# A change to a kernel

A Trainium2 kernel in Tile for eight cores. Each change is traced through the code before it is run; then its result is given, and at the end why.

## The inputs

From the reference program:

~~~python
kernel_name = 'mk_prb_d1_jaxref_r2_a3d7d2'
~~~

The reference program's inputs, by name, type and shape, before any split over the cores:

~~~text
L0_attn_x: bfloat16 [4, 2048, 512]
L0_attn_g: bfloat16 [512]
L0_attn_Wqkv: bfloat16 [512, 1536]
L0_attn_Wo: bfloat16 [512, 512]
L0_ffn_wg: bfloat16 [512, 128]
L0_ffn_we: bfloat16 [128, 512, 512]
~~~

## The kernel

This version passes the check below.

~~~python
import contextlib
import ml_dtypes
import numpy as np
import concourse.bass as bass
import concourse.tile as tile
from concourse import mybir
from concourse.libnrt import ArmIdentity, get_dma_mask_from_physical
F32 = mybir.dt.float32
BF = mybir.dt.bfloat16
F16 = mybir.dt.float16
I32 = mybir.dt.int32
U32 = mybir.dt.uint32
ALU = mybir.AluOpType
ACTF = mybir.ActivationFunctionType
AX = mybir.AxisListType
GROUPS = [list(range(8))]
SCALE = 1.0 / (32.0 ** 0.5)
SHIFT = 20.0
ZMAX = 1e30
RC = 192
ZROW = 16 * RC + 16384
def input_shard_spec():
    return {"L0_ffn_we": (("core_a", "core_b", "hbm"), None, None)}
def _consts():
    i = np.arange(128)
    h = np.zeros((128, 6, 128), np.float16)
    h[:, 0] = i[None, :]
    h[:, 1] = np.eye(128)
    h[:, 2] = i[None, :] > i[:, None]
    h[:, 3] = (i[None, :] > i[:, None]) & (i[None, :] // 8 == i[:, None] // 8)
    h[:, 4] = 1
    h[:, 5] = i[None, :] <= i[:, None]
    ir = np.zeros((16, 8, 32), np.float16)
    for r in range(8):
        ir[:, r, :16] = 1024 * r * np.eye(16)
        ir[:, r, 16:] = RC * r * np.eye(16)
    b = np.concatenate([np.eye(128), np.ones((128, 128))], 1).astype(ml_dtypes.bfloat16)
    tok = (i[:, None] + 128 * np.arange(8)[None, :]).astype(np.float32)
    m = np.repeat((i[None, :] < i[:, None]).astype(np.int8)[:, None, :], 4, 1)
    return h, ir, b, tok, m
def kernel(tc, ins, outs):
    nc = tc.nc
    xf = ins["L0_attn_x"].rearrange("b s d -> (b s) d")
    out = outs[0].rearrange("b s d -> (b s) d")
    g_d, wqkv_d, wo_d = ins["L0_attn_g"], ins["L0_attn_Wqkv"], ins["L0_attn_Wo"]
    wg_d, we_d = ins["L0_ffn_wg"], ins["L0_ffn_we"]
    pid = nc.partition_id()
    with tc.sbuf_pool(name="per", bufs=1) as per, \
         tc.sbuf_pool(name="wk", bufs=3) as wk, \
         tc.tile_pool(name="dr", bufs=1, space=bass.MemoryType.DRAM) as dr, \
         tc.psum_pool(name="psS", bufs=2) as psS, \
         tc.psum_pool(name="psT", bufs=1) as psT, \
         tc.psum_pool(name="psM", bufs=2) as psM, \
         tc.psum_pool(name="psO", bufs=1) as psO:
        def P(shape, dt, name):
            return per.tile(shape, dt, name=name, tag=name)
        wep_cm = tc.sbuf_pool(name="wep", bufs=6)
        wep = wep_cm.__enter__()
        wyb_cm = tc.sbuf_pool(name="wyb", bufs=1)
        wyb = wyb_cm.__enter__()
        ea_cm = tc.sbuf_pool(name="ea", bufs=1)
        ea = ea_cm.__enter__()
        def E(shape, dt, name):
            return ea.tile(shape, dt, name=name, tag=name)
        x9 = P([128, 9, 512], BF, "x9")
        warm = E([1, 1], F32, "warm")
        nc.vector.memset(warm[:], 0.0)
        nc.scalar.activation(out=warm[:], in_=warm[:], func=ACTF.Exp)
        wg = E([128, 4, 129], BF, "wg")
        nc.scalar.dma_start(out=wg[:, :, 0:128], in_=wg_d[:, :].rearrange("(c p) e -> p c e", p=128))
        h_np, ir_np, b_np, tok_np, m_np = _consts()
        cb = P([128, 256], BF, "cb")
        nc.scalar.dma_start(out=cb[:], in_=nc.inline_tensor(b_np, name="const_b")[:, :])
        pidu = P([128, 1], U32, "pidu")
        nc.gpsimd.dma_start(out=pidu[:], in_=nc.partition_id_tensor[:, :].to_broadcast([128, 1]))
        ch = P([128, 6, 128], F16, "ch")
        nc.gpsimd.dma_start(out=ch[:], in_=nc.inline_tensor(h_np, name="const_h")[:, :, :])
        tokL = P([128, 8], F32, "tokL")
        nc.gpsimd.dma_start(out=tokL[:], in_=nc.inline_tensor(tok_np, name="const_tok")[:, :])
        IR = E([16, 8, 32], F16, "IR")
        nc.gpsimd.dma_start(out=IR[:], in_=nc.inline_tensor(ir_np, name="const_ir")[:, :, :])
        msk = P([128, 4, 128], mybir.dt.int8, "msk")
        nc.gpsimd.dma_start(out=msk[:], in_=nc.inline_tensor(m_np, name="const_m")[:, :, :])
        for a, b in ((1, 3), (3, 5), (5, 7), (7, 9)):
            n = (b - a) * 128
            nc.sync.dma_start(
                out=x9[:, a:b, :],
                in_=xf[bass.ds(pid * 1024 + (a - 1) * 128, n), :].rearrange("(t p) d -> p t d", p=128))
        last = nc.sync.dma_start(out=x9[:, 0, :], in_=xf[bass.ds(((pid * 8 + 63) % 64) * 128, 128), :])
        gb = P([128, 4], BF, "gb")
        wqr = E([128, 4, 1536], BF, "wqr")
        wo = P([128, 4, 512], BF, "wo")
        with tc.issue_after(last.ins):
            with nc.allow_non_contiguous_dma(reason="512 gains, once"):
                nc.sync.dma_start(out=gb[:], in_=g_d[:].rearrange("(c p) -> p c", p=128))
            nc.sync.dma_start(out=wqr[:], in_=wqkv_d[:, :].rearrange("(c p) e -> p c e", p=128))
            lastw = nc.sync.dma_start(out=wo[:], in_=wo_d[:, :].rearrange("(c p) e -> p c e", p=128))
        zero = E([128, 512], BF, "zero")
        nc.gpsimd.memset(zero[:], 0.0)
        SBs = [dr.tile([8 * RC, 512], BF, name=f"SB{h}") for h in range(2)]
        wes = []
        def we_load(e, pool):
            we = pool.tile([128, 4, 512], BF, name="we", tag="we")
            with tc.issue_after(lastw.ins):
                d = nc.sync.dma_start(out=we[:], in_=we_d[e, :, :].rearrange("(c p) f -> p c f", p=128))
            wes.append(we)
            return d
        for e in range(6):
            lastwe = we_load(e, wep)
        zfs = [[], []]
        def zfill(h, lo_, hi_, after=None):
            z = nc.sync.dma_start(out=SBs[h][:].rearrange("(p k) d -> p k d", p=128)[:, lo_:hi_, :],
                                  in_=zero[:].unsqueeze(1).to_broadcast([128, hi_ - lo_, 512]))
            if after is not None:
                tc.add_manual_dep(z.ins, after.ins.name, mybir.DependencyInfo(mybir.DependencyClass.Sync, mybir.DependencyReason.DATA),
                                  reason="keep the DMA queues clear for the exchange")
            zfs[h].append(z)
        with tc.issue_after(lastwe.ins):
            zfill(0, 0, RC // 32)
        idb, onesb = cb[:, 0:128], cb[:, 128:256]
        iota, idh, up, bd, ones, lo = (ch[:, k, :] for k in range(6))
        nc.vector.memset(wg[:, :, 128:129], -1.0 / 512.0)
        csum = E([128, 128], F32, "csum")
        pcs = psM.tile([128, 128], F32, name="pcs", tag="mm")
        for c in range(4):
            nc.tensor.matmul(pcs[:], lhsT=onesb, rhs=wg[:, c, 0:128], start=c == 0, stop=c == 3)
        nc.vector.tensor_copy(out=csum[:], in_=pcs[:])
        lg = E([128, 8, 128], F32, "lg")
        mx = E([128, 8, 8], F32, "mx")
        ix = P([128, 8, 8], U32, "ix")
        ixf = P([128, 8, 2], F32, "ixf")
        M = E([128, 8, 2, 128], F16, "M")
        MT = E([128, 8, 2, 128], F16, "MT")
        MV = E([128, 8, 2, 2, 128], F16, "MV")
        negm = P([128, 9], F32, "negm")
        zrow = P([1, 512], BF, "zrow")
        nc.vector.memset(zrow[:], 0.0)
        rl = P([128, 8, 2], F32, "rl")
        pcn = psO.tile([1, 256], F32, name="pcn", tag="o")
        xts, pgs = [None] * 8, [None] * 2
        def tr(t):
            pt = psS.tile([128, 4, 128], BF, name="ptx", tag="s", padded_shape=[128, 16, 128])
            for c in range(4):
                nc.tensor.transpose(pt[:, c, :], x9[:, t + 1, c * 128:(c + 1) * 128], idb)
            xts[t] = wk.tile([128, 4, 128], BF, name="xt", tag="xt")
            xts.append(nc.scalar.copy(out=xts[t][:], in_=pt[:]))
        def top(a):
            lps = []
            for t in (a, a + 1):
                lp = psM.tile([128, 129], F32, name="lp", tag="mm")
                for c in range(4):
                    nc.tensor.matmul(lp[:], lhsT=xts[t][:, c, :], rhs=wg[:, c, :], start=c == 0, stop=c == 3)
                lps.append(lp)
            for t in (a, a + 1):
                nc.vector.scalar_tensor_tensor(out=lg[:, t, :], in0=csum[:], scalar=lps[t - a][:, 128:129], in1=lps[t - a][:, 0:128],
                                               op0=ALU.mult, op1=ALU.add)
                nc.vector.tensor_copy(out=negm[:, t + 1:t + 2], in_=lps[t - a][:, 128:129])
            for t in (a, a + 1):
                nc.vector.max(out=mx[:, t, :], in_=lg[:, t, :])
            for t in (a, a + 1):
                nc.vector.max_index(out=ix[:, t, :], in_max=mx[:, t, :], in_values=lg[:, t, :])
            nc.vector.tensor_copy(out=ixf[:, a:a + 2, :], in_=ix[:, a:a + 2, 0:2])
            for t in (a, a + 1):
                for c in range(2):
                    m = nc.vector.tensor_scalar(out=M[:, t, c, :], in0=iota, scalar1=ixf[:, t, c:c + 1], scalar2=None, op0=ALU.is_equal)
                    nc.gpsimd.tensor_scalar(out=MV[:, t, c, 0, :], in0=M[:, t, c, :], scalar1=tokL[:, t:t + 1], scalar2=None, op0=ALU.mult)
            return m
        def count(t):
            nc.tensor.matmul(pcn[:], lhsT=ones[:, 0:1], rhs=M[:, t].rearrange("p c e -> p (c e)"), start=t == 0, stop=t == 7)
        def rank(t):
            pr = psT.tile([128, 256], F32, name="pr", tag="tr")
            for j in range(t + 1):
                nc.tensor.matmul(pr[:], lhsT=up if j == t else ones, rhs=M[:, j].rearrange("p c e -> p (c e)"), start=j == 0, stop=j == t)
            for c in range(2):
                junk = wk.tile([128, 128], F16, name="junk", tag="junk")
                nc.vector.scalar_tensor_tensor(out=junk[:], in0=pr[:, c * 128:(c + 1) * 128], scalar=1.0, in1=M[:, t, c, :],
                                               op0=ALU.mult, op1=ALU.mult, accum_out=rl[:, t, c:c + 1])
        pmts = []
        def mtr(q):
            pm = psS.tile([128, 4, 128], F16, name="pmt", tag="s", padded_shape=[128, 16, 128])
            for k in range(4 * q, 4 * q + 4):
                nc.tensor.transpose(pm[:, k - 4 * q, :], M[:, k // 2, k % 2, :], idh)
            nc.scalar.copy(out=MT[:, 2 * q:2 * q + 2].rearrange("p t c e -> p (t c) e"), in_=pm[:])
        cnt = E([1, 258], F16, "cnt")
        nc.vector.memset(cnt[:, 256:258], 0.0)
        cnta = E([1, 8, 258], F16, "cnta")
        tot = E([1, 16], F32, "tot")
        wlt = E([1, 8, 4], F16, "wlt")
        pidf = P([128, 1], F32, "pidf")
        nc.vector.tensor_copy(out=pidf[:], in_=pidu[:])
        nc.vector.memset(wlt[:], 0.0)
        nc.vector.tensor_scalar(out=wlt[:, :, 0], in0=iota[0:1, 0:8], scalar1=pidf[0:1, :], scalar2=None, op0=ALU.is_lt)
        nc.vector.tensor_scalar(out=wlt[:, :, 3], in0=iota[0:1, 0:8], scalar1=pidf[0:1, :], scalar2=None, op0=ALU.is_lt)
        nc.vector.memset(wlt[:, :, 1], 1.0)
        nco = E([128, 3, 2], F16, "nco")
        nc.vector.memset(nco[:, 2, 0:1], 0.0)
        offs = E([128, 2], F16, "offs")
        pos = P([128, 16], F32, "pos")
        rlv = rl[:].rearrange("p t c -> p (t c)")
        with tc.manual_schedule(engines={mybir.EngineType.PE, mybir.EngineType.DVE}):
            tr(0)
            tr(1)
            for p in range(4):
                if p < 3:
                    tr(2 * p + 2)
                if p:
                    rank(2 * p - 2)
                if p < 3:
                    tr(2 * p + 3)
                lastm = top(2 * p)
                if p:
                    rank(2 * p - 1)
                    count(2 * p - 2)
                    count(2 * p - 1)
                if p > 1:
                    mtr(p - 2)
            count(6)
            count(7)
            lasta = nc.scalar.copy(out=cnt[:, 0:256], in_=pcn[:])
            nc.vector.tensor_reduce(out=tot[:], in_=pcn[:].rearrange("p (k o e) -> p o k e", k=2, o=16), axis=AX.XY, op=ALU.add)
            nc.vector.tensor_reduce(out=cnt[:, 256:257], in_=tot[:], axis=AX.X, op=ALU.max)
            pnc = psM.tile([128, 2], F32, name="pnc", tag="mm")
            for c in range(2):
                for t in range(8):
                    nc.tensor.matmul(pnc[:, c:c + 1], lhsT=M[:, t, c, :], rhs=ones[:, 0:1], start=t == 0, stop=t == 7)
            rank(6)
            mtr(2)
            nc.vector.tensor_copy(out=nco[:, 0, :], in_=pnc[:, 0:1].to_broadcast([128, 2]))
            nc.vector.tensor_copy(out=nco[:, 1, :], in_=pnc[:, 1:2].to_broadcast([128, 2]))
            nc.vector.tensor_copy(out=nco[:, 2, 1:2], in_=pnc[:, 0:1])
            rank(7)
            mtr(3)
            pof = psO.tile([128, 2], F32, name="pof", tag="o")
            nc.tensor.matmul(pof[:], lhsT=bd, rhs=nco[:, 0, :], start=True, stop=False)
            nc.tensor.matmul(pof[:], lhsT=bd, rhs=nco[:, 1, :], start=False, stop=False)
            nc.tensor.matmul(pof[:], lhsT=idh, rhs=nco[:, 2, :], start=False, stop=True)
            nc.vector.tensor_copy(out=offs[:], in_=pof[:])
            plo = psO.tile([128, 16], F32, name="plo", tag="o")
            for k in range(16):
                nc.tensor.matmul(plo[:, k:k + 1], lhsT=MT[:, k // 2, k % 2, :], rhs=offs[:, k % 2:k % 2 + 1], start=True, stop=True)
            nc.vector.scalar_tensor_tensor(out=pos[:], in0=plo[:], scalar=1.0, in1=rlv, op0=ALU.add, op1=ALU.add)
            far = E([128, 16], F32, "far")
            nc.vector.tensor_scalar(out=far[:], in0=pos[:], scalar1=float(RC), scalar2=16384.0, op0=ALU.is_gt, op1=ALU.mult)
            nc.vector.tensor_tensor(out=pos[:], in0=pos[:], in1=far[:], op=ALU.add)
            for k in range(0, 16, 2):
                nc.vector.tensor_scalar(out=MV[:, k // 2, 0, 1, :], in0=M[:, k // 2, 0, :], scalar1=pos[:, k:k + 1], scalar2=None, op0=ALU.mult)
                nc.scalar.activation(out=MV[:, k // 2, 1, 1, :], in_=M[:, k // 2, 1, :], func=ACTF.Copy, scale=pos[:, k + 1:k + 2])
        with tc.collective(replica_groups=GROUPS, shared_outs=[cnta[:]], sems=1) as cc:
            (rs,) = cc.sems
            inc = cc.remote_dma_broadcast_einops(cnta[:], cnt[:], remote_sem=rs, repeat="R p f -> S p R f")
            cc.wait_inc(rs, inc, acquire=[cnta[:]])
        pba = psO.tile([128, 2], F32, name="pba", tag="o")
        for r in range(8):
            nc.tensor.matmul(pba[:], lhsT=cnta[0:1, r, 0:128], rhs=wlt[0:1, r, 0:2], start=r == 0, stop=False)
        for r in range(8):
            nc.tensor.matmul(pba[:], lhsT=cnta[0:1, r, 128:256], rhs=wlt[0:1, r, 2:4], start=False, stop=r == 7)
        basec = E([128, 2], F16, "basec")
        bcopy = nc.vector.tensor_copy(out=basec[:], in_=pba[:])
        zfill(0, RC // 32, RC // 16, bcopy)
        zfill(1, 0, RC // 32, bcopy)
        plc = psO.tile([128, 16], F32, name="plc", tag="o")
        for k in range(16):
            nc.tensor.matmul(plc[:, k:k + 1], lhsT=MT[:, k // 2, k % 2, :], rhs=basec[:, k % 2:k % 2 + 1], start=True, stop=True)
        loc = P([128, 16], F32, "loc")
        nc.vector.tensor_tensor(out=loc[:], in0=plc[:], in1=rlv, op=ALU.add)
        pTa = psT.tile([128, 128], F32, name="pTa", tag="tr")
        pTb = psO.tile([128, 128], F32, name="pTb", tag="o")
        for k in range(16):
            oh = wk.tile([128, 128], F16, name="oh", tag="oh")
            nc.vector.tensor_scalar(out=oh[:], in0=iota, scalar1=loc[:, k:k + 1], scalar2=None, op0=ALU.is_equal)
            nc.tensor.matmul(pTa[:], lhsT=MV[:, k // 2, k % 2, 0, :], rhs=oh[:], start=k == 0, stop=k == 15)
            nc.tensor.matmul(pTb[:], lhsT=MV[:, k // 2, k % 2, 1, :], rhs=oh[:], start=k == 0, stop=k == 15)
        tb = E([128, 2, 128], F16, "tb")
        nc.scalar.copy(out=tb[:, 0, :], in_=pTa[:])
        tbcopy = nc.vector.tensor_copy(out=tb[:, 1, :], in_=pTb[:])
        tbr = E([16, 8, 256], F16, "tbr")
        with tc.collective(replica_groups=GROUPS, shared_outs=[tbr[:]], sems=1) as cc:
            (rs,) = cc.sems
            inc = cc.remote_dma_broadcast_einops(tbr[:], tb[:].rearrange("p a s -> p (a s)"), remote_sem=rs,
                                                 rearrange="R (S p) f -> S p R f")
            cc.wait_inc(rs, inc, acquire=[tbr[:]])
        occ = E([16, 8, 128], F16, "occ")
        ocmp = nc.vector.tensor_scalar(out=occ[:], in0=tbr[:, :, 128:256], scalar1=0.0, scalar2=None, op0=ALU.is_gt)
        pix = psO.tile([128, 32], F32, name="pix", tag="o")
        for r in range(8):
            nc.tensor.matmul(pix[:], lhsT=occ[:, r, :], rhs=IR[:, r, :], start=r == 0, stop=False)
            nc.tensor.matmul(pix[:, 0:16], lhsT=tbr[:, r, 0:128], rhs=idh[0:16, 0:16], start=False, stop=False)
            lastp = nc.tensor.matmul(pix[:, 16:32], lhsT=tbr[:, r, 128:256], rhs=idh[0:16, 0:16], start=False, stop=r == 7)
        idx = P([128, 16], I32, "idx")
        nc.vector.tensor_copy(out=idx[:], in_=pix[:, 0:16])
        dix = P([128, 16], I32, "dix")
        lastd = nc.vector.tensor_scalar(out=dix[:], in0=pix[:, 16:32], scalar1=-1.0, scalar2=None, op0=ALU.add)
        def rsq(o, v, eps, n):
            a = wk.tile([128, n], F32, name="rsa", tag="rsa")
            h = wk.tile([128, n], I32, name="rsh", tag="rsh")
            nc.vector.tensor_scalar(out=a[:], in0=v, scalar1=eps, scalar2=None, op0=ALU.add)
            nc.vector.tensor_scalar(out=h[:], in0=a[:].bitcast(I32), scalar1=1, scalar2=None, op0=ALU.arith_shift_right)
            nc.vector.tensor_scalar(out=o.bitcast(I32), in0=h[:], scalar1=-1.0, scalar2=float(0x5f3759df), op0=ALU.mult, op1=ALU.add)
            b = wk.tile([128, n], F32, name="rsb", tag="rsb")
            for _ in range(2):
                nc.vector.scalar_tensor_tensor(out=b[:], in0=o, scalar=-0.5, in1=o, op0=ALU.mult, op1=ALU.mult)
                nc.vector.tensor_tensor(out=b[:], in0=b[:], in1=a[:], op=ALU.mult)
                nc.vector.scalar_tensor_tensor(out=o, in0=b[:], scalar=1.5, in1=o, op0=ALU.add, op1=ALU.mult)
        mv = P([128, 9, 2], F32, "mv")
        rstd = P([128, 9], F32, "rstd")
        nmr = P([128, 9], F32, "nmr")
        ss = P([128, 9], F32, "ss")
        nms = P([128, 9], F32, "nms")
        tmp9 = P([128, 9], F32, "tmp9")
        ssq = P([128, 9], F32, "ssq")
        with tc.issue_after(xts[-1].ins):
            for i in range(1, 9):
                junk2 = wk.tile([128, 512], BF, name="junk2", tag="junk2", bufs=1)
                nc.scalar.activation(out=junk2[:], in_=x9[:, i, :], func=ACTF.Square, bias=negm[:, i:i + 1], accum_out=ssq[:, i:i + 1])
        with tc.issue_after(lastm.ins):
            st = wk.tile([128, 6], F32, name="st", tag="st")
            nc.vector.bn_stats(out=st[:], in_=x9[:, 0, :])
            nc.vector.bn_aggr(out=mv[:, 0, :], in_=st[:])
        va = mv[:, :, 1]
        nc.vector.tensor_scalar(out=mv[:, 1:9, 1], in0=ssq[:, 1:9], scalar1=1.0 / 512.0, scalar2=None, op0=ALU.mult)
        nc.vector.tensor_scalar(out=negm[:, 0:1], in0=mv[:, 0, 0:1], scalar1=-1.0, scalar2=None, op0=ALU.mult)
        rsq(rstd[:], va, 1e-5, 9)
        nc.vector.tensor_tensor(out=nmr[:], in0=negm[:], in1=rstd[:], op=ALU.mult)
        nc.vector.tensor_tensor(out=tmp9[:], in0=rstd[:], in1=rstd[:], op=ALU.mult)
        nc.vector.tensor_tensor(out=tmp9[:], in0=tmp9[:], in1=va, op=ALU.mult)
        rsq(ss[:], tmp9[:], 1e-6, 9)
        nc.vector.tensor_tensor(out=ss[:], in0=ss[:], in1=rstd[:], op=ALU.mult)
        nc.vector.tensor_tensor(out=nms[:], in0=negm[:], in1=ss[:], op=ALU.mult)
        gs = P([128, 4], F32, "gs")
        nc.vector.tensor_copy(out=gs[:], in_=gb[:])
        wq = P([128, 4, 1536], F16, "wq")
        for c in range(4):
            with tc.issue_after(lasta.ins):
                nc.scalar.activation(out=wq[:, c, :], in_=wqr[:, c, :], func=ACTF.Copy, scale=gs[:, c:c + 1])
        xaT = P([128, 4, 1152], F16, "xaT")
        for n, i in enumerate((1, 2, 3, 4, 5, 6, 7, 8, 0)):
            xa = wk.tile([128, 512], F16, name="xa", tag="xa")
            with tc.issue_after(lastd.ins) if n > 5 else contextlib.nullcontext():
                (nc.gpsimd if n in (3, 4, 5) else nc.vector).tensor_scalar(out=xa[:], in0=x9[:, i, :], scalar1=ss[:, i:i + 1],
                                                                           scalar2=nms[:, i:i + 1], op0=ALU.mult, op1=ALU.add)
            pxa = psS.tile([128, 4, 128], F16, name="pxa", tag="s", padded_shape=[128, 16, 128])
            with tc.issue_after(lastp.ins) if n > 2 else contextlib.nullcontext():
                for c in range(4):
                    nc.tensor.transpose(pxa[:, c, :], xa[:, c * 128:(c + 1) * 128], idh)
            nc.scalar.copy(out=xaT[:, :, i * 128:(i + 1) * 128], in_=pxa[:])
        tmax = E([1, 1], F32, "tmax")
        nc.vector.tensor_reduce(out=tmax[:], in_=cnta[:, :, 256:257].rearrange("p r o -> p (r o)"), axis=AX.X, op=ALU.max)
        fli = P([1, 1], I32, "fli")
        nc.vector.tensor_scalar(out=fli[:], in0=tmax[:], scalar1=float(RC), scalar2=None, op0=ALU.is_gt)
        tmh = E([1, 1], F16, "tmh")
        nc.vector.tensor_scalar(out=tmh[:], in0=tmax[:], scalar1=float(RC), scalar2=None, op0=ALU.is_gt)
        pfl = psO.tile([128, 1], F32, name="pfl", tag="o")
        nc.tensor.matmul(pfl[:], lhsT=ones[0:1, :], rhs=tmh[:], start=True, stop=True)
        flc = P([128, 1], F32, "flc")
        nc.vector.tensor_copy(out=flc[:], in_=pfl[:])
        own = P([128, 8, 2], U32, "own")
        nc.vector.tensor_scalar(out=own[:], in0=ix[:, :, 0:2], scalar1=4, scalar2=None, op0=ALU.logical_shift_right)
        half = P([128, 8, 2], U32, "half")
        nc.vector.tensor_scalar(out=half[:], in0=ix[:, :, 0:2], scalar1=3, scalar2=1, op0=ALU.logical_shift_right, op1=ALU.bitwise_and)
        rif = P([128, 16], F32, "rif")
        nc.vector.tensor_copy(out=rif[:], in_=own[:].rearrange("p t c -> p (t c)"))
        hfl = P([128, 16], F32, "hfl")
        nc.vector.tensor_copy(out=hfl[:], in_=half[:].rearrange("p t c -> p (t c)"))
        nc.vector.scalar_tensor_tensor(out=rif[:], in0=hfl[:], scalar=8.0, in1=rif[:], op0=ALU.mult, op1=ALU.add)
        nc.vector.scalar_tensor_tensor(out=rif[:], in0=rif[:], scalar=float(RC), in1=pos[:], op0=ALU.mult, op1=ALU.add)
        nc.vector.tensor_scalar(out=rif[:], in0=rif[:], scalar1=-1.0, scalar2=float(16 * RC - 1), op0=ALU.add, op1=ALU.min)
        cif = P([128, 16], F32, "cif")
        nc.vector.tensor_scalar(out=cif[:], in0=loc[:], scalar1=127.0, scalar2=float(16 * RC), op0=ALU.min, op1=ALU.add)
        nc.vector.scalar_tensor_tensor(out=cif[:], in0=ixf[:].rearrange("p t c -> p (t c)"), scalar=128.0, in1=cif[:], op0=ALU.mult, op1=ALU.add)
        nc.vector.tensor_tensor(out=cif[:], in0=cif[:], in1=rif[:], op=ALU.subtract)
        nc.vector.scalar_tensor_tensor(out=cif[:], in0=cif[:], scalar=flc[:], in1=rif[:], op0=ALU.mult, op1=ALU.add)
        nc.vector.tensor_scalar(out=hfl[:], in0=loc[:], scalar1=128.0, scalar2=None, op0=ALU.is_ge)
        nc.vector.tensor_scalar(out=rif[:], in0=cif[:], scalar1=-1.0, scalar2=float(ZROW), op0=ALU.mult, op1=ALU.add)
        nc.vector.tensor_tensor(out=rif[:], in0=rif[:], in1=hfl[:], op=ALU.mult)
        ci = P([128, 16], I32, "ci")
        nc.vector.tensor_tensor(out=ci[:], in0=cif[:], in1=rif[:], op=ALU.add)
        nrv = P([128, 8], F32, "nrv")
        nc.vector.tensor_tensor(out=nrv[:], in0=mx[:, :, 0], in1=rstd[:, 1:9], op=ALU.mult)
        nc.vector.tensor_scalar(out=nrv[:], in0=nrv[:], scalar1=-1.0, scalar2=None, op0=ALU.mult)
        Zg = P([128, 8], F32, "Zg")
        for t in range(8):
            ej = wk.tile([128, 128], F32, name="ej", tag="ej")
            nc.scalar.activation(out=ej[:], in_=lg[:, t, :], func=ACTF.Exp, bias=nrv[:, t:t + 1], scale=rstd[:, t + 1:t + 2],
                                 accum_out=Zg[:, t:t + 1])
        with tc.issue_after(lastd.ins):
            p2 = P([128, 8], F32, "p2")
            nc.vector.tensor_tensor(out=p2[:], in0=mx[:, :, 1], in1=rstd[:, 1:9], op=ALU.mult)
            nc.vector.tensor_tensor(out=p2[:], in0=p2[:], in1=nrv[:], op=ALU.add)
            nc.scalar.activation(out=p2[:], in_=p2[:], func=ACTF.Exp)
            p1 = P([128, 8], F32, "p1")
            nc.vector.reciprocal(out=p1[:], in_=Zg[:])
            nc.vector.tensor_tensor(out=p2[:], in0=p2[:], in1=p1[:], op=ALU.mult)
            den = P([128, 8], F32, "den")
            nc.vector.tensor_tensor(out=den[:], in0=p1[:], in1=p2[:], op=ALU.add)
            nc.vector.tensor_scalar(out=den[:], in0=den[:], scalar1=1.1920928955078125e-07, scalar2=None, op0=ALU.max)
            nc.vector.reciprocal(out=den[:], in_=den[:])
            gw = P([128, 8, 2], F32, "gw")
            nc.vector.tensor_tensor(out=gw[:, :, 0], in0=p1[:], in1=den[:], op=ALU.mult)
            nc.vector.tensor_tensor(out=gw[:, :, 1], in0=p2[:], in1=den[:], op=ALU.mult)
            nc.vector.scalar_tensor_tensor(out=gw[:].rearrange("p t c -> p (t c)"), in0=loc[:], scalar=128.0, in1=gw[:].rearrange("p t c -> p (t c)"),
                                           op0=ALU.is_lt, op1=ALU.mult)
            nc.vector.tensor_tensor(out=gw[:], in0=gw[:], in1=rstd[:, 1:9].unsqueeze(2).to_broadcast([128, 8, 2]), op=ALU.mult)
        rp9 = P([128, 9], F32, "rp9")
        nc.vector.tensor_scalar(out=rp9[:], in0=rstd[:], scalar1=1.0, scalar2=None, op0=ALU.add)
        ea_cm.__exit__(None, None, None)
        wep2_cm = tc.sbuf_pool(name="wep2", bufs=8)
        wep2 = wep2_cm.__enter__()
        GB = dr.tile([16 * RC + 16384 + 1, 512], BF, name="GB")
        nc.gpsimd.dma_start(out=GB[ZROW:ZROW + 1, :], in_=zrow[:])
        YB = wyb.tile([128, 16, 512], BF, name="YB", tag="YB")
        scat = []
        Xns = {}
        def gate(d, after):
            tc.add_manual_dep(d.ins, after.ins.name, mybir.DependencyInfo(mybir.DependencyClass.Sync, mybir.DependencyReason.DATA),
                              reason="order of the bulk loads")
        gate(we_load(6, wep2), tbcopy)
        gate(we_load(7, wep2), ocmp)
        gate(we_load(8, wep2), lastd)
        def rows(e):
            G = wk.tile([128, 512], BF, name="G", tag="G", bufs=6)
            nc.gpsimd.indirect_dma_start(out=G[:], out_offset=None, in_=xf[:, :], in_offset=bass.IndirectOffsetOnAxis(ap=idx[:, e:e + 1], axis=0))
            st = wk.tile([128, 6], F32, name="st", tag="st")
            m2 = wk.tile([128, 2], F32, name="m2", tag="m2")
            nc.vector.bn_stats(out=st[:], in_=G[:])
            nc.vector.bn_aggr(out=m2[:], in_=st[:])
            Xns[e] = wk.tile([128, 512], BF, name="Xn", tag="Xn", bufs=5)
            sub = nc.vector.tensor_scalar(out=Xns[e][:], in0=G[:], scalar1=m2[:, 0:1], scalar2=None, op0=ALU.subtract)
            if e + 9 < 16:
                gate(we_load(e + 9, wep2 if e < 5 else wep), sub)
            if e == 5:
                zfill(1, RC // 32, RC // 16, sub)
        e0 = 0
        for n in (2, 2, 4, 4, 4):
            for k in range(n):
                rows(e0 + k)
            for k in range(n):
                e = e0 + k
                we = wes[e]
                pt = (psO if e % 2 else psT).tile([128, 4, 128], BF, name="pt", tag="o" if e % 2 else "tr")
                for c in range(4):
                    nc.tensor.transpose(pt[:, c, :], Xns[e][:, c * 128:(c + 1) * 128], idb)
                XT = wk.tile([128, 4, 128], BF, name="XT", tag="XT")
                nc.scalar.copy(out=XT[:], in_=pt[:])
                py = psM.tile([128, 512], F32, name="py", tag="mm")
                for c in range(4):
                    nc.tensor.matmul(py[:], lhsT=XT[:, c, :], rhs=we[:, c, :], start=c == 0, stop=c == 3)
                nc.scalar.copy(out=YB[:, e, :], in_=py[:])
                sc = nc.gpsimd.indirect_dma_start(out=SBs[e // 8][:, :], out_offset=bass.IndirectOffsetOnAxis(ap=dix[:, e:e + 1], axis=0), in_=YB[:, e, :],
                                                  in_offset=None, bounds_check=8 * RC - 1, oob_is_err=False)
                for o in scat[e // 8 * 8:]:
                    tc.declare_no_dep(sc.ins, o.ins, reason="experts send disjoint rows")
                for z in zfs[e // 8]:
                    tc.add_manual_dep(sc.ins, z.ins.name, mybir.DependencyInfo(mybir.DependencyClass.Sync, mybir.DependencyReason.DATA), reason="zero fill first")
                scat.append(sc)
            e0 += n
            if e0 in (8, 16):
                h = e0 // 8 - 1
                with tc.collective(replica_groups=GROUPS, shared_outs=[GB[:]], sems=1) as cc:
                    (rs,) = cc.sems
                    inc = cc.remote_dma_broadcast_einops(GB[8 * RC * h:8 * RC * (h + 1), :].rearrange("(n r) d -> n (r d)", r=8),
                                                         SBs[h][:].rearrange("(n r) d -> n (r d)", r=8),
                                                         remote_sem=rs, rearrange="R (S i) n -> S (R i) n", exact_deps=True)
                    for o in scat[8 * h:]:
                        tc.add_manual_dep(cc.last_trigger.ins, o.ins.name, mybir.DependencyInfo(mybir.DependencyClass.Sync, mybir.DependencyReason.DATA),
                                          reason="all rows")
                    cc.wait_inc(rs, inc, acquire=[GB[:]])
        over = nc.gpsimd.value_load(fli[0:1, 0:1])
        with tc.If(over > 0):
            with tc.collective(replica_groups=GROUPS, shared_outs=[GB[:]], sems=1) as cc:
                (rs,) = cc.sems
                YD = GB[16 * RC:16 * RC + 16384, :].rearrange("(r e p) f -> r e p f", r=8, e=16)
                inc = 0
                for q in range(4):
                    inc += cc.remote_dma_broadcast_einops(YD[:, 4 * q:4 * q + 4].rearrange("r e p f -> p r e f"), YB[:, 4 * q:4 * q + 4, :],
                                                          remote_sem=rs, repeat="R p e f -> S p R e f", exact_deps=True)
                cc.wait_inc(rs, inc, acquire=[GB[:]])
        wep2_cm.__exit__(None, None, None)
        wyb_cm.__exit__(None, None, None)
        wep_cm.__exit__(None, None, None)
        par = P([128, 1], F32, "par")
        odd = P([128, 1], U32, "odd")
        nc.vector.tensor_scalar(out=odd[:], in0=pidu[:], scalar1=1, scalar2=None, op0=ALU.bitwise_and)
        nc.vector.tensor_copy(out=par[:], in_=odd[:])
        nc.vector.tensor_scalar(out=par[:], in0=par[:], scalar1=1.0, scalar2=1e30, op0=ALU.subtract, op1=ALU.mult)
        shf = P([128, 1], F32, "shf")
        nc.vector.memset(shf[:], -SHIFT)
        qT = P([128, 4, 1024], BF, "qT")
        kT = P([128, 4, 1152], BF, "kT")
        V = P([128, 9, 16, 33], BF, "V")
        nc.gpsimd.memset(V[:, :, :, 32:33], 1.0)
        def big():
            return psS.tile([128, 512], F32, name="pq", tag="s", padded_shape=[128, 1024])
        for (lo_, hi_) in ((128, 640), (640, 1152), (0, 128)):
            n = hi_ - lo_
            for hg in range(4):
                if lo_:
                    pq = big()
                    for c in range(4):
                        nc.tensor.matmul(pq[:], lhsT=wq[:, c, hg * 128:(hg + 1) * 128], rhs=xaT[:, c, lo_:hi_], start=c == 0, stop=c == 3)
                    nc.scalar.copy(out=qT[:, hg, lo_ - 128:hi_ - 128], in_=pq[:])
                pk = big()
                for c in range(4):
                    nc.tensor.matmul(pk[:, 0:n], lhsT=wq[:, c, 512 + hg * 128:512 + (hg + 1) * 128], rhs=xaT[:, c, lo_:hi_], start=c == 0, stop=c == 3)
                nc.vector.tensor_copy(out=kT[:, hg, lo_:hi_], in_=pk[:, 0:n])
        for i in range(9):
            pv = big()
            for c in range(4):
                nc.tensor.matmul(pv[:], lhsT=xaT[:, c, i * 128:(i + 1) * 128], rhs=wq[:, c, 1024:1536], start=c == 0, stop=c == 3)
            nc.scalar.copy(out=V[:, i, :, 0:32], in_=pv[:].rearrange("p (h d) -> p h d", h=16))
        dg = xaT[:].rearrange("p c q -> p (c q)")[:, 0:2048].bitcast(BF).rearrange("p (k q) -> p k q", k=16)
        for k in range(16):
            nc.vector.tensor_scalar(out=dg[:, k, :], in0=idb, scalar1=gw[:, k // 2, k % 2:k % 2 + 1], scalar2=None, op0=ALU.mult)
        oA = P([128, 8, 16, 32], BF, "oA")
        Zall = P([128, 16, 8], F32, "Zall")
        vds, sps, pes, pus, pos_ = {}, {}, {}, {}, {}
        def diff(t):
            vds[t] = wk.tile([128, 16, 33], BF, name="vd", tag="vd")
            nc.vector.tensor_tensor(out=vds[t][:], in0=V[:, t], in1=V[:, t + 1], op=ALU.subtract)
        def scores(n):
            t, u, w = n // 4, n // 2 % 2, n % 2
            sp = psS.tile([128, 2, 2, 2, 128], F32, name="sp", tag="s")
            sps[n] = sp
            for hh in range(2):
                hg = 2 * u + hh
                for pc_ in range(2):
                    k0 = (t + pc_) * 128
                    for r in range(2):
                        rr = slice(64 * w + 32 * r, 64 * w + 32 * r + 32)
                        nc.tensor.matmul(sp[:, r, hh, pc_, :], lhsT=kT[rr, hg, k0:k0 + 128], rhs=qT[rr, hg, t * 128:(t + 1) * 128],
                                         start=True, stop=True)
        def probs(n):
            sp = sps.pop(n)
            if n < 4:
                for r in range(2):
                    nc.vector.tensor_scalar(out=sp[:, r, :, 0], in0=sp[:, r, :, 0], scalar1=par[:], scalar2=None, op0=ALU.add)
            nc.vector.copy_predicated(out=sp[:, :, :, 1, :], mask=msk[:].rearrange("p (r h) q -> p r h q", r=2), data=sp[:, :, :, 0, :])
            pe = wk.tile([128, 2, 2, 128], BF, name="pe", tag="pe", bufs=4)
            nc.scalar.activation(out=pe[:], in_=sp[:, :, :, 1, :], func=ACTF.Exp, bias=shf[:], scale=SCALE)
            pu = wk.tile([128, 2, 2, 128], BF, name="pu", tag="pu", bufs=4)
            nc.gpsimd.affine_select(out=pu[:].rearrange("p r h q -> p (r h) q"), in_=pe[:].rearrange("p r h q -> p (r h) q"),
                                    pattern=[[0, 4], [-1, 128]], compare_op=ALU.is_gt, fill=0.0, base=0, channel_multiplier=1)
            pes[n], pus[n] = pe, pu
        def values(n):
            t, u, w = n // 4, n // 2 % 2, n % 2
            if w == 0:
                pos_[n // 2] = (psO if u else psT).tile([128, 8, 33], F32, name="po", tag="o" if u else "tr")
            po, pe, pu = pos_[n // 2], pes.pop(n), pus.pop(n)
            for hh in range(2):
                for r in range(2):
                    h = (2 * u + hh) * 4 + 2 * w + r
                    s = hh * 4 + 2 * w + r
                    nc.tensor.matmul(po[:, s, :], lhsT=pe[:, r, hh, :], rhs=V[:, t + 1, h, :], start=True, stop=False)
                    nc.tensor.matmul(po[:, s, :], lhsT=pu[:, r, hh, :], rhs=vds[t][:, h, :], start=False, stop=True)
            if w == 1:
                k = n // 2
                nc.vector.reciprocal(out=Zall[:, k, :], in_=po[:, :, 32])
                nc.vector.tensor_tensor(out=oA[:, t, 8 * u:8 * u + 8, :], in0=po[:, :, 0:32],
                                        in1=Zall[:, k, :].unsqueeze(2).to_broadcast([128, 8, 32]), op=ALU.mult)
        bigp_cm = tc.sbuf_pool(name="bigp", bufs=1)
        bigp = bigp_cm.__enter__()
        bigs = [bigp.tile([128, 8, 1, 512], BF, name=f"big{q}", tag=f"big{q}") for q in range(8)]
        fin = bigp.tile([128, 8, 512], BF, name="fin", tag="fin")
        phys = {ArmIdentity(k, n=128).logical: k for k in range(128)}
        is0 = pid == 0
        ys, pfs, Rs, oTs = [], {}, {}, {}
        def fetch(j):
            y = bigp.tile([128, 512], BF, name="y", tag="y", bufs=16)
            nc.gpsimd.indirect_dma_start(out=y[:], out_offset=None, in_=GB[:, :], in_offset=bass.IndirectOffsetOnAxis(ap=ci[:, j:j + 1], axis=0))
            ys.append(y)
        def resid(t):
            i = t + 1
            Rs[t] = wk.tile([128, 512], F32, name="R", tag="R")
            nc.scalar.activation(out=Rs[t][:], in_=x9[:, i, :], func=ACTF.Identity, scale=rp9[:, i:i + 1], bias=nmr[:, i:i + 1])
        def mix(t):
            pfs[t] = psM.tile([128, 512], F32, name="pf", tag="mm")
            for c in range(2):
                nc.tensor.matmul(pfs[t][:], lhsT=dg[:, 2 * t + c, :], rhs=ys[2 * t + c][:], start=c == 0, stop=False)
        def turn(t):
            pt = psM.tile([128, 4, 128], BF, name="pt", tag="mm", padded_shape=[128, 8, 128])
            for c in range(4):
                nc.tensor.transpose(pt[:, c, :], oA[:, t].rearrange("p h d -> p (h d)")[:, c * 128:(c + 1) * 128], idb)
            oTs[t] = wk.tile([128, 4, 128], BF, name="oT", tag="oT")
            nc.scalar.copy(out=oTs[t][:], in_=pt[:])
        def proj(t, cs):
            for c in cs:
                nc.tensor.matmul(pfs[t][:], lhsT=oTs[t][:, c, :], rhs=wo[:, c, :], start=False, stop=c == 3)
        def finish(t):
            nc.vector.tensor_tensor(out=fin[:, t, :], in0=pfs[t][:], in1=Rs[t][:], op=ALU.add)
        def combine(t):
            resid(t)
            mix(t)
            turn(t)
            proj(t, range(4))
            finish(t)
        zok = P([128, 128], BF, "zok")
        zct = P([128, 1], F32, "zct")
        zch = P([128, 1], BF, "zch")
        bad = P([1, 2], F16, "bad")
        bads = P([1, 8, 2], F16, "bads")
        def check_sums():
            zv = Zall[:].rearrange("p k s -> p (k s)")
            nc.vector.tensor_scalar(out=zok[:], in0=zv, scalar1=ZMAX, scalar2=None, op0=ALU.is_lt)
            nc.vector.scalar_tensor_tensor(out=zok[:], in0=zv, scalar=1.0 / ZMAX, in1=zok[:], op0=ALU.is_gt, op1=ALU.mult, accum_out=zct[:])
            nc.vector.tensor_copy(out=zch[:], in_=zct[:])
            pzb = psO.tile([1, 1], F32, name="pzb", tag="o")
            nc.tensor.matmul(pzb[:], lhsT=zch[:], rhs=onesb[:, 0:1], start=True, stop=True)
            nc.vector.tensor_scalar(out=bad[:], in0=pzb[:].to_broadcast([1, 2]), scalar1=16383.5, scalar2=None, op0=ALU.is_lt)
        def step(n):
            if n < 32:
                scores(n)
                probs(n)
            if 3 <= n < 35:
                values(n - 3)
            if n % 4 == 0 and n < 32:
                diff(n // 4)
            if n % 2 == 0 and n // 2 + 4 < 16:
                fetch(n // 2 + 4)
            t, k = (n - 7) // 4, (n - 7) % 4
            if 0 <= t < 8 and k == 0:
                turn(t)
                resid(t)
            if 0 <= t < 8 and k == 1:
                mix(t)
            if 0 <= t < 8 and k == 2:
                proj(t, (0, 1))
            if n == 36:
                check_sums()
            if 0 <= t < 8 and k == 3:
                proj(t, (2, 3))
                finish(t)
        for j in range(4):
            fetch(j)
        with tc.manual_schedule(engines={mybir.EngineType.PE, mybir.EngineType.DVE, mybir.EngineType.Activation,
                                         mybir.EngineType.Pool}):
            for n in range(39):
                step(n)
        def exact(t):
            wqf = wq[:].rearrange("p c e -> p (c e)")
            S = wqf[:, 0:2048].bitcast(F32).rearrange("p (h k) -> p h k", h=4)
            Pe = wqf[:, 2048:3072].bitcast(BF).rearrange("p (h k) -> p h k", h=4)
            PT = wqf[:, 3072:4096].bitcast(BF).rearrange("p (h k) -> p h k", h=8)
            for hg in range(4):
                for w in range(2):
                    ps = psS.tile([128, 2, 512], F32, name="ps", tag="s")
                    for r in range(2):
                        rr = slice(64 * w + 32 * r, 64 * w + 32 * r + 32)
                        nc.tensor.matmul(ps[:, r, 0:256], lhsT=qT[rr, hg, t * 128:(t + 1) * 128], rhs=kT[rr, hg, t * 128:(t + 2) * 128], start=True, stop=True)
                    nc.scalar.copy(out=S[:, 2 * w:2 * w + 2, :], in_=ps[:, :, 0:256])
                if t == 0:
                    nc.vector.tensor_scalar(out=S[:, :, 0:128], in0=S[:, :, 0:128], scalar1=par[:], scalar2=None, op0=ALU.add)
                nc.gpsimd.affine_select(out=S, in_=S, pattern=[[0, 4], [1, 256]], compare_op=ALU.is_gt, fill=-1e30, base=0, channel_multiplier=-1)
                nc.gpsimd.affine_select(out=S, in_=S, pattern=[[0, 4], [-1, 256]], compare_op=ALU.is_ge, fill=-1e30, base=128, channel_multiplier=1)
                sm = wk.tile([128, 4], F32, name="sm", tag="sm")
                nc.vector.tensor_reduce(out=sm[:], in_=S, axis=AX.X, op=ALU.max)
                nc.vector.tensor_tensor(out=S, in0=S, in1=sm[:].unsqueeze(2).to_broadcast([128, 4, 256]), op=ALU.subtract)
                nc.scalar.activation(out=Pe, in_=S, func=ACTF.Exp, scale=SCALE)
                pt = psT.tile([128, 8, 128], BF, name="ptp", tag="tr")
                for k in range(8):
                    nc.tensor.transpose(pt[:, k, :], Pe[:, k // 2, k % 2 * 128:k % 2 * 128 + 128], idb)
                nc.scalar.copy(out=PT, in_=pt[:])
                po = psO.tile([128, 4, 33], F32, name="pox", tag="o")
                for k in range(8):
                    nc.tensor.matmul(po[:, k // 2, :], lhsT=PT[:, k, :], rhs=V[:, t + k % 2, hg * 4 + k // 2, :], start=k % 2 == 0, stop=k % 2 == 1)
                nc.vector.reciprocal(out=sm[:], in_=po[:, :, 32])
                nc.vector.tensor_tensor(out=oA[:, t, 4 * hg:4 * hg + 4, :], in0=po[:, :, 0:32],
                                        in1=sm[:].unsqueeze(2).to_broadcast([128, 4, 32]), op=ALU.mult)
        NG, TG = 8, 1
        with tc.collective(replica_groups=GROUPS, shared_outs=[b[:] for b in bigs] + [bads[:]], sems=NG + 1) as cc:
            for q in range(NG):
                if q == NG - 1:
                    binc = cc.remote_dma_broadcast_einops(bads[:], bad[:], remote_sem=cc.sems[NG], repeat="R p f -> S p R f")
                for arm in tc.SwitchCoreId([mybir.EngineType.Pool], n=128):
                    r = arm.logical % 8
                    dst = phys[arm.logical - r]
                    msk_ = get_dma_mask_from_physical(int(arm), dst)
                    cc.remote_dma(bigs[q][:, r], fin[:, q * TG:(q + 1) * TG, :], remote_sem=cc.sems[q],
                                  pid=ArmIdentity(dst, n=128).pa.pnc, routing_id=arm.pa.rid, dma_engine_mask=msk_)
                    if r == 0:
                        tot = sum(bin(get_dma_mask_from_physical(phys[arm.logical + j], int(arm))).count("1") for j in range(8))
                        cc.wait_inc(cc.sems[q], tot, acquire=[bigs[q][:]])
            cc.wait_inc(cc.sems[NG], binc, acquire=[bads[:]])
        def store(only):
            for q in range(NG):
                for r in range(8):
                    nc.sync.dma_start(out=out[r * 1024 + q * 128:r * 1024 + (q + 1) * 128, :].rearrange("(t p) d -> p t d", p=128), in_=bigs[q][:, r],
                                      cond=only)
        store(is0)
        redo = P([1, 1], I32, "redo")
        nc.vector.tensor_reduce(out=redo[:], in_=bads[:].rearrange("p r o -> p (r o)"), axis=AX.X, op=ALU.max)
        anybad = nc.values_load(redo[0:1, 0:1])
        with tc.If(anybad > 0):
            for t in range(8):
                exact(t)
                combine(t)
            with tc.collective(replica_groups=GROUPS, shared_outs=[b[:] for b in bigs], sems=1) as cc:
                inc = 0
                for q in range(NG):
                    inc += cc.remote_dma_broadcast_einops(bigs[q][:].rearrange("p r t d -> p r (t d)"), fin[:, q * TG:(q + 1) * TG, :].rearrange("p t d -> p (t d)"),
                                                          remote_sem=cc.sems[0], repeat="R p f -> S p R f")
                cc.wait_inc(cc.sems[0], inc, acquire=[b[:] for b in bigs])
            store(is0)
        bigp_cm.__exit__(None, None, None)
~~~

## The check

Each version is built for the chip and then run in the instruction-level simulator with its race detector on. The run must end, and the outputs must be finite and agree with the reference within bounds. A version can fail by a data race, a semaphore race, a deadlock, NaN or inf, wrong values, a read of memory that it has not written, or a refusal by the build. The simulator fills memory that was never written with NaN and refuses most reads of bytes that still belong to an earlier tile. Tile gives a tile its slot at its first write; tiles of one tag take their slots in the order in which the code first writes them, while other ready work may be reordered; a deadlock over slots is found when the kernel is built.

## Change 1, to the kernel above

~~~diff
--- before.py
+++ after.py
@@ -98,25 +98,29 @@
         zero = E([128, 512], BF, "zero")
         nc.gpsimd.memset(zero[:], 0.0)
         SBs = [dr.tile([8 * RC, 512], BF, name=f"SB{h}") for h in range(2)]
-        wes = []
+        wes, bulk = [], [lastw]
         def we_load(e, pool):
-            we = pool.tile([128, 4, 512], BF, name="we", tag="we")
-            with tc.issue_after(lastw.ins):
-                d = nc.sync.dma_start(out=we[:], in_=we_d[e, :, :].rearrange("(c p) f -> p c f", p=128))
+            we = pool if isinstance(pool, bass.AP) else pool.tile([128, 4, 512], BF, name="we", tag="we")[:]
+            with tc.issue_after(bulk[-1].ins):
+                d = nc.sync.dma_start(out=we, in_=we_d[e, :, :].rearrange("(c p) f -> p c f", p=128))
+            bulk.append(d)
             wes.append(we)
             return d
         for e in range(6):
-            lastwe = we_load(e, wep)
+            we_load(e, wep)
         zfs = [[], []]
         def zfill(h, lo_, hi_, after=None):
-            z = nc.sync.dma_start(out=SBs[h][:].rearrange("(p k) d -> p k d", p=128)[:, lo_:hi_, :],
-                                  in_=zero[:].unsqueeze(1).to_broadcast([128, hi_ - lo_, 512]))
+            with tc.issue_after(bulk[-1].ins):
+                z = nc.sync.dma_start(out=SBs[h][:].rearrange("(p k) d -> p k d", p=128)[:, lo_:hi_, :],
+                                      in_=zero[:].unsqueeze(1).to_broadcast([128, hi_ - lo_, 512]))
+            bulk.append(z)
             if after is not None:
                 tc.add_manual_dep(z.ins, after.ins.name, mybir.DependencyInfo(mybir.DependencyClass.Sync, mybir.DependencyReason.DATA),
                                   reason="keep the DMA queues clear for the exchange")
             zfs[h].append(z)
-        with tc.issue_after(lastwe.ins):
-            zfill(0, 0, RC // 32)
+        zfill(0, 0, RC // 32)
+        oA = P([128, 8, 16, 32], BF, "oA")
+        V = P([128, 9, 16, 33], BF, "V")
         idb, onesb = cb[:, 0:128], cb[:, 128:256]
         iota, idh, up, bd, ones, lo = (ch[:, k, :] for k in range(6))
         nc.vector.memset(wg[:, :, 128:129], -1.0 / 512.0)
@@ -403,7 +407,7 @@
         rp9 = P([128, 9], F32, "rp9")
         nc.vector.tensor_scalar(out=rp9[:], in0=rstd[:], scalar1=1.0, scalar2=None, op0=ALU.add)
         ea_cm.__exit__(None, None, None)
-        wep2_cm = tc.sbuf_pool(name="wep2", bufs=8)
+        wep2_cm = tc.sbuf_pool(name="wep2", bufs=5)
         wep2 = wep2_cm.__enter__()
         GB = dr.tile([16 * RC + 16384 + 1, 512], BF, name="GB")
         nc.gpsimd.dma_start(out=GB[ZROW:ZROW + 1, :], in_=zrow[:])
@@ -413,9 +417,10 @@
         def gate(d, after):
             tc.add_manual_dep(d.ins, after.ins.name, mybir.DependencyInfo(mybir.DependencyClass.Sync, mybir.DependencyReason.DATA),
                               reason="order of the bulk loads")
-        gate(we_load(6, wep2), tbcopy)
-        gate(we_load(7, wep2), ocmp)
-        gate(we_load(8, wep2), lastd)
+        oAf = oA[:].rearrange("p t h d -> p (t h d)")
+        gate(we_load(6, oAf[:, 0:2048].rearrange("p (c f) -> p c f", c=4)), tbcopy)
+        gate(we_load(7, oAf[:, 2048:4096].rearrange("p (c f) -> p c f", c=4)), ocmp)
+        gate(we_load(8, V[:].rearrange("p i h d -> p (i h d)")[:, 0:2048].rearrange("p (c f) -> p c f", c=4)), lastd)
         def rows(e):
             G = wk.tile([128, 512], BF, name="G", tag="G", bufs=6)
             nc.gpsimd.indirect_dma_start(out=G[:], out_offset=None, in_=xf[:, :], in_offset=bass.IndirectOffsetOnAxis(ap=idx[:, e:e + 1], axis=0))
@@ -486,7 +491,6 @@
         nc.vector.memset(shf[:], -SHIFT)
         qT = P([128, 4, 1024], BF, "qT")
         kT = P([128, 4, 1152], BF, "kT")
-        V = P([128, 9, 16, 33], BF, "V")
         nc.gpsimd.memset(V[:, :, :, 32:33], 1.0)
         def big():
             return psS.tile([128, 512], F32, name="pq", tag="s", padded_shape=[128, 1024])
@@ -510,7 +514,6 @@
         dg = xaT[:].rearrange("p c q -> p (c q)")[:, 0:2048].bitcast(BF).rearrange("p (k q) -> p k q", k=16)
         for k in range(16):
             nc.vector.tensor_scalar(out=dg[:, k, :], in0=idb, scalar1=gw[:, k // 2, k % 2:k % 2 + 1], scalar2=None, op0=ALU.mult)
-        oA = P([128, 8, 16, 32], BF, "oA")
         Zall = P([128, 16, 8], F32, "Zall")
         vds, sps, pes, pus, pos_ = {}, {}, {}, {}, {}
         def diff(t):
~~~

### Trace

1. Hunks in order.
 - `we_load`/`zfill`: a list `bulk` starts as `[lastw]`. Every weight load and zero fill now sits under `tc.issue_after(bulk[-1].ins)` and is appended. `we_load` accepts an AP or a pool, and `wes` holds APs.
 - `oA` (8*16*32*2 = 8192 bytes per partition) and `V` (9*16*33*2 = 9504 bytes) are requested early from `per`. Their later requests are removed.
 - `wep2` goes from 8 to 5 buffers of 4096 bytes.
 - `we_load(6..8)` target two halves of `oA` and the first 2048 elements of `V`.

2. Are the new operands legal? `oAf[:, 0:2048]` and `oAf[:, 2048:4096]` tile `oA` exactly (8*512 = 4096 elements). `V` has 4752 elements, of which 2048 are used. Each view becomes [128, 4, 512] BF with partitions in dim 0, matching the DMA source. The consumer `rhs=we[:, c, :]` indexes an AP as it did a tile. This closes.

3. Who writes these bytes before a read? Loads 6, 7 and 8 write them, and experts 6, 7 and 8 read them. Later `nc.gpsimd.memset(V[:, :, :, 32:33], 1.0)` and `nc.scalar.copy(out=V[:, i, :, 0:32], ...)` rewrite all 33 columns of V. `values` writes all of `oA` before `turn` reads it. These are accesses to the same named tiles, so Tile tracks the write-after-read against the expert matmuls. No later rename separates them, so this closes.

4. Slot counts. `rows(e)` loads `e + 9` from `wep2 if e < 5 else wep`. So e=0..4 loads 9, 10, 11, 12, 13: five tiles for five buffers. e=5 and e=6 load 14 and 15 in `wep`, reusing the slots of weights 0 and 1. The groups are `(2, 2, 4, 4, 4)`, so experts 0 and 1 are consumed before `rows(4)` is even written. The pool counts close.

5. The new chain on the sync queue, in order: `lastw`, we0..we5, z0a, z0b (gate `bcopy`), z1a (gate `bcopy`), we6 (`tbcopy`), we7 (`ocmp`), we8 (`lastd`), we9 (sub of row 0), we10, we11, we12, we13 (sub of row 4), we14 (sub of row 5), z1b, we15 (sub of row 6). At e=5, `gate(we_load(e + 9, ...), sub)` runs first and appends we14. Then `zfill(1, RC // 32, RC // 16, sub)` is placed after we14. The gates are themselves met in increasing order: `bcopy`, `tbcopy`, `ocmp`, `lastd`, then the subtractions. Row 5's subtraction needs its own gather, its `bn_stats` and `bn_aggr`, and the `G` (6) and `Xn` (5) buffers. No gate alone forms a cycle.

6. What does z1b read? `in_=zero[:].unsqueeze(1)...`. `zero = E([128, 512], BF, "zero")` belongs to `ea`, and `ea_cm.__exit__` is executed before `wep2` is opened, so z1b is traced after the pool is closed. The release of a tile depends on all its accessors, so the bytes of `zero` are not free until z1b has read them. Before the change z1b had no `issue_after` edge: it waited only for row 5's subtraction. A weight load wanting those bytes could therefore wait for it, with z1b going ahead on the sync queue. The new edge removes that freedom.

7. Do `wep2` tiles take the bytes of `zero`? `wep2` opens directly after `ea` closes, with `wep` and `wyb` still open, so its space is that which `ea` gave back. If tags are laid out in the order they are requested, `ea` begins with `warm` (4 bytes padded), `wg` 4*129*2 = 1032, `IR` 8*32*2 = 512, `wqr` 4*1536*2 = 12288, then `zero` 1024. So `zero` starts near 13.9 KB and ends near 15 KB. `wep2` covers 5*4096 = 20480 bytes, and its fourth buffer spans 12288 to 16384, holding `zero`. That buffer goes to the fourth tile written, we12.
 If the layout follows first writes instead, the memset of `zero` has no input and comes early, so it would still lie low. If the pool's space passes on as a whole, already we9 waits for `zero`. The exact allocator lines are not printed, so the particular buffer is an inference.

8. The resulting wait: we12 needs the release of `zero`. That release needs z1b. z1b is `issue_after` we14, we14 after we13, and we13 after we12. Each load is on `nc.sync`, so the edges bind the same engine's order. we12 → zero's release → z1b → we14 → we13 → we12 closes on itself. With we9 in place of we12 the loop has the same form.

9. Could another route break it? `zfill` takes `bulk[-1]`, which at e=5 is we14 without exception. No copy of `zero` exists outside `ea`, and the five `wep2` buffers have no alternative tile. A first write cannot take bytes whose release has not been issued, and a deadlock over slots is found when the kernel is built.

10. Remaining places. Loads 6, 7 and 8 no longer need `ea` space, so they progress. Scatter waits on `zfs[1]` only from e=8, after z1b is listed, and would be fine if z1b issued. For space, `oA` and `V` were already in `per` and merely start earlier. If slots are placed dynamically the early peak grows by 17.3 KiB while `ea` is live. The total cannot be formed from the printed lines alone, because padding and placement are not shown. Races: the new accesses are ordinary tracked DMA writes, and the declared independence still concerns only scatters.

11. Weighing. The aliasing of `oA` and `V` holds. The one serious finding is the chain combined with the late read of `zero` from the closed pool: the last zero fill is ordered behind weight loads that need the bytes it still reads. That would be met at build time, before any value or race. The uncertainty is only the placement of `zero` inside the 20 KB of `wep2`, and possibly an earlier space refusal. The forecast is a deadlock.

Verdict before the run: it deadlocks (chance of passing: 14 in 100).

### Result

The version deadlocked.

~~~text
concourse.bass_interp.DeadlockException: Deadlock detected!
Tile pt_1322 (needed by I-1323, InstMatmult from kernel.py::446) is waiting for a slot of tag 'tr' of pool 'psT' (bufs=1); all of that tag's slots are held by pt_1290.
Tile XT_1295 (needed by I-1296, InstTensorCopy from kernel.py::448) is waiting for a slot of tag 'XT' (without tag= or offset=, a tile's tag is its name) of pool 'wk' (bufs=3); all of that tag's slots are held by XT_1207, XT_1223, XT_1239.
Tile pt_1338 (needed by I-1339, InstMatmult from kernel.py::446) is waiting for a slot of tag 'o' of pool 'psO' (bufs=1); all of that tag's slots are held by pt_1306.
If the tiles on a line above must be live at the same time, raise bufs= for their tag or give some of them another tag.
Core 0, ins I-909, BassTilePoolBoundary (release boundary of pool ea) from kernel.py::409 deadlocked waiting for instruction I-1055, InstDMACopy from kernel.py::114 to complete in instruction I-909
Core 0, ins I-910, BassTilePoolBoundary (alloc boundary of pool wep2) from kernel.py::411 deadlocked waiting for instruction I-909, BassTilePoolBoundary (release boundary of pool ea) from kernel.py::409 to complete in instruction I-910
Core 0, ins I-930, InstDMACopy from kernel.py::105 deadlocked waiting for instruction I-910, BassTilePoolBoundary (alloc boundary of pool wep2) from kernel.py::411 to complete in instruction I-930
Core 0, ins I-942, InstDMACopy from kernel.py::105 deadlocked waiting for instruction I-910, BassTilePoolBoundary (alloc boundary of pool wep2) from kernel.py::411 to complete in instruction I-942
Core 0, ins I-942, InstDMACopy from kernel.py::105 deadlocked waiting for instruction I-930, InstDMACopy from kernel.py::105 to start in instruction I-942
Core 0, ins I-986, InstDMACopy from kernel.py::105 deadlocked waiting for instruction I-942, InstDMACopy from kernel.py::105 to start in instruction I-986
[cut]
~~~

## Trying a fix

Steps 6 and 8 found this. I-909, the release of `ea`, waits for I-1055, the zero fill; I-910 (`wep2`) waits for I-909, and loads I-930 and I-942 for I-910. The whole pool waits, not only we12. The message is cut before the edge back to I-1055. The last fill must be queued ahead of we9.

~~~diff
--- before.py
+++ after.py
@@ -431,8 +431,8 @@
             Xns[e] = wk.tile([128, 512], BF, name="Xn", tag="Xn", bufs=5)
             sub = nc.vector.tensor_scalar(out=Xns[e][:], in0=G[:], scalar1=m2[:, 0:1], scalar2=None, op0=ALU.subtract)
+            if e == 0:
+                zfill(1, RC // 32, RC // 16, sub)
             if e + 9 < 16:
                 gate(we_load(e + 9, wep2 if e < 5 else wep), sub)
-            if e == 5:
-                zfill(1, RC // 32, RC // 16, sub)
         e0 = 0
         for n in (2, 2, 4, 4, 4):
~~~

The last fill now follows we8 and waits for row 0's subtraction, neither of which needs `wep2`. `ea` can then be released, and we9 to we13 fill the five buffers; we14 and we15 reuse buffers that early experts free. The fill still precedes every scatter from expert 8 on, and no byte of space is added. What remains is a fault hidden behind the deadlock, in the reuse of `oA` and `V` or in the space total. Chance of passing: 84 in 100.

The patched version passed the check.

The run confirms that the fill, gated on row 0's subtraction and queued ahead of we9, ends the wait and lets `ea` close; the patched version was not run on a chip. The patch cures the fault and keeps the chain. It gives up the later gate on row 5's subtraction. "The last fill must be queued ahead of we9" is too strong: without its `issue_after` edge, as before the change, the fill could also release `ea`.

## Why change 1 failed

The rule that decides the case comes from the message: the release boundary of a pool waits for the pool's late readers, and by default every tile of the pool opened in its space waits for that boundary, wherever the late-read tile lies.

The other half of the cycle is read from the diff, since the message is cut before it: through `bulk` the late fill follows we14, which follows we9 to we13 in turn.

Before the change the late fill had only its gate on `sub` and no `issue_after` edge, and the only `issue_after` edge of each load was to `lastw`, so the fill could go ahead and release `ea`.

On a chip. The build stops while the instructions are being ordered, so no program exists and nothing reaches a chip.

The trace in hindsight. The forecast was right, by the real cause. Steps 6 and 8 decided it.

Step 7 guessed at placement; the result settles that doubt, since the wait is on the boundary of all of `ea`. Its alternative, "already we9 waits for `zero`", is the one that holds.

Step 8's "we12 needs the release of `zero`" is true but too narrow: weights 9 to 13 all do. Step 5's "No gate alone forms a cycle" stands.

Step 10 left the space total open. The patched version adds no space and passes, so the early `oA` and `V` fit.

To carry over. When DMA issues are newly chained in one order, check whether a late link still reads a tile of a pool already closed while an earlier link writes into a pool opened after it in its space; by default the pool boundary completes the cycle wherever the tile lies.
